# A change to a kernel

A Trainium2 kernel in Tile for eight cores. Each change is traced through the code before it is run; then its result is given, and at the end why.

## The inputs

From the reference program:

~~~python
kernel_name = 'mk_decoder_preln_d1_seqx_r4_003765'
~~~

The reference program's inputs, by name, type and shape, before any split over the cores:

~~~text
x: bfloat16 [4, 1024, 256]
ctx_2048: bfloat16 [4, 64, 512]
L0_attn_w_qkva: bfloat16 [256, 768]
L0_attn_gamma: bfloat16 [256]
L0_xattn_Wq: bfloat16 [256, 1024]
L0_xattn_Wkv: bfloat16 [512, 2048]
L0_xattn_null_kv: bfloat16 [2, 64]
L0_xattn_Wout: bfloat16 [1024, 256]
L0_xattn_ln_scale: bfloat16 [256]
L0_xattn_ln_bias: bfloat16 [256]
L0_ffn_w_gate: bfloat16 [1024, 256]
L0_ffn_w_up: bfloat16 [1024, 256]
L0_ffn_w_down: bfloat16 [256, 1024]
~~~

## The kernel

This version passes the check below. Parts that the changes do not touch are left out, as marked.

~~~python
import concourse.bass as bass
import concourse.tile as tile
from concourse import mybir
from concourse.libnrt import PhysicalAddress, get_dma_mask_from_physical, logical_to_physical_core_id
ALU = mybir.AluOpType
ACTF = mybir.ActivationFunctionType
AX = mybir.AxisListType
ET = mybir.EngineType
BF = mybir.dt.bfloat16
F32 = mybir.dt.float32
F16 = mybir.dt.float16
ALL = ("core_a", "core_b", "hbm")
MAGIC = 12582912.0
def input_shard_spec():
    return {
        "x": (("core_a", "core_b"), None, None),
        "L0_xattn_Wq": (None, ALL),
        "L0_xattn_Wout": (ALL, None),
        "L0_ffn_w_gate": (ALL, None),
        "L0_ffn_w_up": (ALL, None),
        "L0_ffn_w_down": (None, ALL),
    }
def _peers(arm):
    base = arm.logical - arm.logical % 8
    def to(rank):
        ph = logical_to_physical_core_id(base + rank, arm.pa.node_id)
        pa = PhysicalAddress.from_phys(ph, node_id=arm.pa.node_id)
        mask = get_dma_mask_from_physical(arm.pa.phys, ph)
        return dict(pid=pa.pnc, routing_id=pa.rid, dma_engine_mask=mask)
    def frm(rank):
        ph = logical_to_physical_core_id(base + rank, arm.pa.node_id)
        return bin(get_dma_mask_from_physical(ph, arm.pa.phys)).count("1")
    return arm.logical % 8, to, frm
SIM_SAFE = 75.0
Q4_FLOOR = 1e-5 * (1e-5 ** 0.5)
def kernel(tc, ins, outs):
    nc = tc.nc
    V, S, G, T = nc.vector, nc.scalar, nc.gpsimd, nc.tensor
    x = ins["x"]
    def AP(k):
        t = ins[k]
        return t[tuple(slice(None) for _ in t.shape)]
    out = outs[0]
    GROUP = [list(range(8))]
# ... lines 45 to 48 left out
    ):
        def big(name, dt=F32, shape=None):
            return pp.tile(shape or [128, 1024], dt, name=name, tag="big", bufs=2)
        def sm(name, dt=F32, shape=None):
            return pp.tile(shape or [128, 512], dt, name=name, tag="sm", bufs=4)
        def ct(name, shape, dt):
            return cp.tile(shape, dt, name=name)
# ... lines 56 to 58 left out
        S.dma_start(out=xt[:, 4:8], in_=xsrc[:, 4:8])
# ... lines 60 to 81 left out
        wf = ct("wf", [128, 3, 256], BF)
# ... lines 83 to 88 left out
        xo = ct("xo", [128, 4, 256], BF)
        nc.sync.dma_start(out=xo[:], in_=x[0, bass.ds(half * 512, 512)].rearrange("(t p) d -> p t d", p=128))
        lnsb = ct("lnsb", [128, 256], BF)
        lnbb = ct("lnbb", [128, 256], BF)
# ... lines 93 to 99 left out
        ident = ct("ident", [128, 128], BF)
        G.affine_select(out=ident[:], in_=onesb[:], pattern=[[-1, 128]], compare_op=ALU.is_equal, fill=0.0, base=0, channel_multiplier=1)
        eps5 = ct("eps5", [128, 1], F32)
        V.memset(eps5[:], 1e-5)
        nh = ct("nh", [128, 1], F32)
        V.memset(nh[:], -0.5)
        wst = ct("wst", [128, 4], F32)
        m1536 = ct("m1536", [128, 1], F32)
# ... lines 108 to 118 left out
        idenh = ct("idenh", [128, 128], F16)
        G.tensor_copy(idenh[:], ident[:])
        hsel = ct("hsel", [128, 8, 16], BF)
        G.memset(hsel[:], 0.0)
        for R in range(8):
            G.memset(hsel[0:64, R, 2 * R:2 * R + 1], 1.0)
            G.memset(hsel[64:128, R, 2 * R + 1:2 * R + 2], 1.0)
        esel = ct("esel", [16, 8, 128], BF)
        def warm(n, where=None):
            pwm = (where or big)("pwm", F32, [128, 512])
            for _ in range(n):
                T.matmul(pwm[:], lhsT=wrm[:, 0:128], rhs=wrm[:], start=True, stop=True)
        yT = ct("yT", [128, 2, 512], BF)
        av = ct("av", [128, 8, 520], BF)
        wsg = ct("wsg", [128, 8, 4], F32)
        nbg = ct("nbg", [128, 8, 1], F32)
        nst = ct("nst", [128, 1], F32)
        fw = ct("fw", [128, 8, 768], BF)
# ... lines 137 to 141 left out
        ) as cc:
# ... lines 143 to 156 left out
            tv = ct("tv", [128, 8], F32)
            def proj(hf, g):
                d = sm("pqkv%d" % g)
                for c in range(2):
                    T.matmul(d[:], lhsT=wg[:, c, g], rhs=xnT[:, hf, c], start=(c == 0), stop=(c == 1))
                return d
            ALLE = {ET.PE, ET.Activation, ET.DVE, ET.Pool}
            with tc.manual_schedule(engines=ALLE):
# ... lines 165 to 169 left out
                sts = {t: wp.tile([128, 6], F32, name="st1", bufs=6) for t in (0, 1, 2, 4, 5, 6)}
# ... lines 171 to 201 left out
                def kvmm(g):
                    for c in range(4):
                        T.matmul(pk[:, g], lhsT=wkv[:, c, g], rhs=ctxT[:, c], start=(c == 0), stop=(c == 3))
                def kvev(g, dst, scl):
                    for h2 in range(2):
                        ps_ = slice(h2 * 64, h2 * 64 + 64)
                        S.activation(dst[ps_, :, h2, :], pk[ps_, g].rearrange("p (b k) -> p b k", b=4), ACTF.Copy, scale=scl)
                pxs = [sm("px", BF, [128, 2, 512]) for _ in range(2)]
                def xn1(tt):
                    hf, t = tt // 4, tt % 4
                    xn = wp.tile([128, 256], BF, name="xn", bufs=8)
                    V.tensor_scalar(xn[:], xt[:, tt], mv1[:, tt, 0:1], r1[:, tt:tt + 1], ALU.subtract, ALU.mult)
                    for c in range(2):
                        T.transpose(pxs[hf][:, c, t * 128:(t + 1) * 128], xn[:, c * 128:(c + 1) * 128], ident[:])
                kvmm(0)
                for tt in range(4):
# ... lines 218 to 229 left out
                a0 = proj(0, 2)
                S.activation(a_s[:, 0], a0[:], ACTF.Sigmoid)
                kv0 = proj(0, 1)
                for tt in range(5, 8):
                    xn1(tt)
                V.tensor_copy(xnT[:, 1], pxs[1][:])
                V.tensor_tensor_scan(sc[:, 0], a_s[:, 0], kv0[:], 0.0, ALU.mult, ALU.add)
                a1 = proj(1, 2)
                S.activation(a_s[:, 1], a1[:], ACTF.Sigmoid)
# ... lines 239 to 271 left out
                pes = [sm("pe", BF, [16, 4, 128]) for _ in range(2)]
                for g in range(2):
                    for i in range(4):
                        T.transpose(pes[g][:, i], hsel[:, g * 4 + i], ident[:])
                    V.tensor_copy(esel[:, g * 4:g * 4 + 4], pes[g][:])
                cc.wait_inc(s_y, n_y.pop(), acquire=[yT[:]])
                warm(2)
                S.preload_act_table_set("natural_log_exp_and_others")
# ... lines 280 to 289 left out
                def norm2(u):
                    px2 = sm("px2", BF, [128, 2, 256])
                    for i in range(2):
                        t = 2 * u + i
                        x2n = wp.tile([128, 256], BF, name="x2n")
                        V.tensor_scalar(x2n[:], x2[:, t], mv2[:, t, 0:1], r2[:, t:t + 1], ALU.subtract, ALU.mult)
                        for c in range(2):
                            T.transpose(px2[:, c, i * 128:(i + 1) * 128], x2n[:, c * 128:(c + 1) * 128], ident[:])
                    S.copy(x2T[:, :, u * 256:(u + 1) * 256], px2[:])
                def sums():
                    wsp = sm("wsp", F32, [128, 4])
                    T.matmul(wsp[:], lhsT=ones[:], rhs=wsum[:], start=True, stop=True)
                    V.tensor_copy(wst[:], wsp[:])
                    return cc.remote_dma_broadcast_einops(wsg[:], wst[:], remote_sem=s_ws, repeat="R p f -> S p R f")
                def bound():
                    S.activation(sqA[:], snd[:, :, 0, 0:256].rearrange("p b (c j) -> p c b j", c=2), ACTF.Square)
                    S.activation(sqN[:].rearrange("p c h -> p (c h)"), snd[:, 0, 0, 512:516], ACTF.Square)
                def bound2():
                    pnrm = sm("pnrm", F32, [128, 512])
                    for c in range(2):
                        T.matmul(pnrm[:], lhsT=onesb[:], rhs=sqA[:, c].rearrange("p b j -> p (b j)"), start=(c == 0), stop=(c == 1))
                    pnr2 = sm("pnr2", F32, [128, 2])
                    for c in range(2):
                        T.matmul(pnr2[:], lhsT=onesb[:], rhs=sqN[:, c], start=(c == 0), stop=(c == 1))
                    n3 = ct("n3", [128, 3], F32)
                    V.tensor_copy(n3[:, 1:3], pnr2[:])
                    V.tensor_reduce(n3[:, 0:1], pnrm[:], axis=AX.X, op=ALU.max)
                    V.tensor_reduce(nst[:], n3[:], axis=AX.X, op=ALU.max)
                    return cc.remote_dma_broadcast_einops(nbg[:], nst[:], remote_sem=s_nb, repeat="R p f -> S p R f")
# ... lines 319 to 327 left out
                lvs = [wp.tile([128, 2], F32, name="lv2") for _ in range(2)]
                def stats2(u):
                    s2s = [wp.tile([128, 6], F32, name="st2") for _ in range(2)]
                    for i in range(2):
                        V.bn_stats(s2s[i][:], x2[:, 2 * u + i])
                    for i in range(2):
                        V.bn_aggr(mv2[:, 2 * u + i], s2s[i][:])
                    us = slice(2 * u, 2 * u + 2)
                    S.activation(lvs[u][:], mv2[:, us, 1], ACTF.Ln, bias=eps5[:])
                    S.activation(r2[:, us], lvs[u][:], ACTF.Exp, scale=-0.5)
                V.tensor_tensor(x2[:, 0:2], pys[0][:], xo[:, 0:2], ALU.add)
                n_ws = sums()
                stats2(0)
                bound()
                V.tensor_tensor(x2[:, 2:4], pys[1][:], xo[:, 2:4], ALU.add)
                norm2(0)
                cc.wait_inc(s_av, n_av, acquire=[av[:]])
                P = ct("P", [128, 8, 512], BF)
                H = [slice(0, 256), slice(256, 512)]
                def sims(u, R4):
                    pst = big("pst", F32, [128, 4, 256])
                    for i in range(4):
                        R = R4 * 4 + i
                        for c in range(2):
                            T.matmul(pst[:, i], lhsT=av[:, R, c * 128:(c + 1) * 128], rhs=x2T[:, c, H[u]], start=(c == 0), stop=(c == 1))
                    S.activation(P[:, R4 * 4:R4 * 4 + 4, H[u]], pst[:], ACTF.Exp)
                stats2(1)
                sims(0, 0)
                norm2(1)
                n_nb = bound2()
                sims(0, 1)
                for t in range(4):
                    G.tensor_tensor(x2b[:, t], x2[:, t], lnbb[:], ALU.add)
                cc.wait_inc(s_ws, n_ws, acquire=[wsg[:]])
                cc.wait_inc(s_nb, n_nb, acquire=[nbg[:]])
                anul = ct("anul", [128, 2, 16], BF)
                for c in range(2):
                    V.tensor_copy(anul[:, c].rearrange("p (r n) -> p r n", r=8), av[:, :, 512 + 2 * c:514 + 2 * c])
                nsel = ct("nsel", [128, 2, 16], BF)
                for o in range(2):
                    V.tensor_copy(nsel[:, o].rearrange("p (r n) -> p r n", r=8), av[:, :, 516 + 2 * o:518 + 2 * o])
                nbad = ct("nbad", [128, 1], F32)
                V.tensor_reduce(nbad[:], nbg[:].rearrange("p r f -> p f r"), axis=AX.X, op=ALU.max)
                wmean = ct("wmean", [128, 3], F32)
                V.tensor_reduce(wmean[:], wsg[:, :, 0:3].rearrange("p r f -> p f r"), axis=AX.X, op=ALU.add)
                bad = ct("bad", [128, 1], mybir.dt.int32)
                V.tensor_scalar(bad[:], nbad[:], (SIM_SAFE / 16.0) ** 2, None, ALU.is_gt)
                V.tensor_scalar(wmean[:], wmean[:], 1.0 / 262144.0, 1e-5, ALU.mult, ALU.max)
                wsc = ct("wsc", [128, 3], F32)
                V.reciprocal(wsc[:], wmean[:])
                th = ct("th", [128, 3, 256], F16)
                tb = ct("tb", [128, 3, 256], BF)
                for m in range(3):
                    V.tensor_scalar(th[:, m], wf[:, m], wsc[:, m:m + 1], 1536.0, ALU.mult, ALU.add)
                V.tensor_scalar(th[:], th[:], -1536.0, 1.0, ALU.add, ALU.min)
                V.tensor_scalar(tb[:], th[:], -1.0, None, ALU.max)
                Pn = ct("Pn", [16, 512], BF)
                vwn = ct("vwn", [16, 256], BF)
                sims(1, 0)
                sims(1, 1)
                for u in range(2):
                    pnt = sm("pnt", F32, [16, 256])
                    for c in range(2):
                        T.matmul(pnt[:], lhsT=anul[:, c], rhs=x2T[:, c, H[u]], start=(c == 0), stop=(c == 1))
                    S.activation(Pn[:, H[u]], pnt[:], ACTF.Exp)
                pvn = sm("pvn", BF, [16, 256])
                for o in range(2):
                    T.transpose(pvn[:, o * 128:(o + 1) * 128], nsel[:, o], ident[:])
                V.tensor_copy(vwn[:], pvn[:])
                with tc.If(nc.values_load(bad[0:1, 0:1], engines=[ET.PE, ET.DVE, ET.Activation], min_val=0, max_val=1) != 0, preferred_fallthrough_block=False):
                    mT = ct("mT", [16, 512], BF)
                    pmT = sm("pmT", BF, [16, 512])
                    for t in range(4):
                        ps = big("ps")
                        pn = sm("pn", F32, [128, 16])
                        for c in range(2):
                            lt = x2T[:, c, t * 128:(t + 1) * 128]
                            for q in range(2):
                                T.matmul(ps[:, q * 512:(q + 1) * 512], lhsT=lt, rhs=av[:, q * 4:q * 4 + 4, c * 128:(c + 1) * 128], start=(c == 0), stop=(c == 1))
                            T.matmul(pn[:], lhsT=lt, rhs=anul[:, c], start=(c == 0), stop=(c == 1))
                        nmx = wp.tile([128, 16], F32, name="nmx")
                        V.tensor_reduce(nmx[:], ps[:].rearrange("p (h k) -> p h k", h=16), axis=AX.X, op=ALU.max, negate=True)
                        nmb = wp.tile([128, 16], BF, name="nmb")
                        V.scalar_tensor_tensor(nmb[:], pn[:], -1.0, nmx[:], ALU.mult, ALU.min)
                        T.transpose(pmT[:, t * 128:(t + 1) * 128], nmb[:], ident[:])
                    V.tensor_copy(mT[:], pmT[:])
                    for u in range(2):
                        us = slice(u * 256, (u + 1) * 256)
                        pnt = sm("pnt2", F32, [16, 256])
                        for c in range(2):
                            T.matmul(pnt[:], lhsT=anul[:, c], rhs=x2T[:, c, us], start=(c == 0), stop=False)
                        T.matmul(pnt[:], lhsT=ident[0:16, 0:16], rhs=mT[:, us], start=False, stop=True)
                        S.activation(Pn[:, us], pnt[:], ACTF.Exp)
                        for R4 in range(2):
                            pst = big("pst2", F32, [128, 4, 256])
                            for i in range(4):
                                R = R4 * 4 + i
                                for c in range(2):
                                    T.matmul(pst[:, i], lhsT=av[:, R, c * 128:(c + 1) * 128], rhs=x2T[:, c, us], start=(c == 0), stop=False)
                                T.matmul(pst[:, i], lhsT=esel[:, R], rhs=mT[:, us], start=False, stop=True)
                            S.activation(P[:, R4 * 4:R4 * 4 + 4, us], pst[:], ACTF.Exp)
                rT = ct("rT", [16, 512], BF)
                def denom(u):
                    pz = sm("pz", F32, [16, 256])
                    for R in range(8):
                        T.matmul(pz[:], lhsT=hsel[:, R], rhs=P[:, R, H[u]], start=(R == 0), stop=False)
                    T.matmul(pz[:], lhsT=ident[0:16, 0:16], rhs=Pn[:, H[u]], start=False, stop=True)
                    lz = wp.tile([16, 256], F32, name="lz")
                    S.activation(lz[:], pz[:], ACTF.Ln)
                    S.activation(rT[:, H[u]], lz[:], ACTF.Exp, scale=-1.0)
                def bcast(u, R4):
                    pb = big("pb", F32, [128, 4, 256])
                    for i in range(4):
                        T.matmul(pb[:, i], lhsT=esel[:, R4 * 4 + i], rhs=rT[:, H[u]], start=True, stop=True)
                    V.tensor_tensor(P[:, R4 * 4:R4 * 4 + 4, H[u]], P[:, R4 * 4:R4 * 4 + 4, H[u]], pb[:], ALU.mult)
                denom(0)
                denom(1)
                S.preload_act_table_set("silu_and_others")
                fsnd = ct("fsnd", [128, 768], BF)
                pt = sm("pt", BF, [128, 768])
                for m in range(3):
                    for c in range(2):
                        T.transpose(pt[:, (m * 2 + c) * 128:(m * 2 + c + 1) * 128], tb[:, m, c * 128:(c + 1) * 128], ident[:])
                V.tensor_copy(fsnd[:], pt[:])
                n_fw = cc.remote_dma_broadcast_einops(fw[:], fsnd[:], remote_sem=s_fw, repeat="R p f -> S p R f")
                cc.wait_inc(s_fw, n_fw, acquire=[fw[:]])
                V.tensor_tensor(Pn[:, H[0]], Pn[:, H[0]], rT[:, H[0]], ALU.mult)
                bcast(0, 0)
                bcast(0, 1)
                bcast(1, 0)
                warm(2, sm)
                x3 = ct("x3", [128, 4, 256], F32)
                res = ct("res", [128, 4, 256], BF)
                gu = ct("gu", [128, 4, 2], F32)
                gd = ct("gd", [128, 4, 1], F32)
                fl = ct("fl", [128, 4, 1], F32)
                xiT = ct("xiT", [128, 2, 512], BF)
                ssq = ct("ssq", [128, 4], F32)
                r3 = ct("r3", [128, 4], F32)
                sx = ct("sx", [128, 4], F32)
                nm = ct("nm", [128, 4], F32)
                mx = ct("mx", [128, 4], F32)
                s1 = ct("s1", [128, 4], F32)
                vs = ct("vs", [128, 4], F32)
                r4 = ct("r4", [128, 4], F32)
                am = ct("am", [128, 4], F32)
                pos = {}
                def oproj(u):
                    po = sm("po", F32, [128, 2, 256])
                    pos[u] = po
                    for i in range(2):
                        t = 2 * u + i
                        tsl = slice(t * 128, (t + 1) * 128)
                        for R in range(8):
                            T.matmul(po[:, i], lhsT=P[:, R, tsl], rhs=av[:, R, 256:512], start=(R == 0), stop=False)
                        T.matmul(po[:, i], lhsT=Pn[:, tsl], rhs=vwn[:], start=False, stop=True)
                def ln3(u):
                    us = slice(2 * u, 2 * u + 2)
                    for i in range(2):
                        jk = wp.tile([128, 256], BF, name="jk")
                        S.activation(jk[:], pos[u][:, i], ACTF.Square, accum_out=ssq[:, 2 * u + i:2 * u + i + 1])
                    G.tensor_scalar(ssq[:, us], ssq[:, us], 1.0 / 256.0, 1e-6, ALU.mult, ALU.add)
                    G.tensor_tensor(r3[:, us], ssq[:, us], nh[:].to_broadcast([128, 2]), ALU.pow)
                    t1s = [wp.tile([128, 256], F32, name="t1") for _ in range(2)]
                    for i in range(2):
                        t = 2 * u + i
                        V.scalar_tensor_tensor(t1s[i][:], pos[u][:, i], r3[:, t:t + 1], lnsb[:], ALU.mult, ALU.mult)
                    for i in range(2):
                        t = 2 * u + i
                        V.tensor_tensor_reduce(x3[:, t], t1s[i][:], x2b[:, t], 1.0, 0.0, ALU.add, ALU.add, sx[:, t:t + 1])
                    V.tensor_scalar(nm[:, us], sx[:, us], -1.0 / 256.0, None, ALU.mult)
                xcs = {}
                def centre(u):
                    xc = wp.tile([128, 2, 256], F32, name="xc")
                    xcs[u] = xc
                    for i in range(2):
                        S.activation(xc[:, i], x3[:, 2 * u + i], ACTF.Identity, bias=nm[:, 2 * u + i:2 * u + i + 1])
                def sqx(u):
                    us = slice(2 * u, 2 * u + 2)
                    for i in range(2):
                        t = 2 * u + i
                        jk = wp.tile([128, 256], BF, name="jk")
                        S.activation(jk[:], xcs[u][:, i], ACTF.Square, accum_out=vs[:, t:t + 1])
                    G.tensor_scalar(vs[:, us], vs[:, us], 1.0 / 256.0, 1e-5, ALU.mult, ALU.add)
                    G.tensor_tensor(r4[:, us], vs[:, us], nh[:].to_broadcast([128, 2]), ALU.pow)
                    G.tensor_tensor(am[:, us], mx[:, us], r4[:, us], ALU.mult)
                xis = {}
                def quant(u):
                    us = slice(2 * u, 2 * u + 2)
                    V.tensor_reduce(mx[:, us], xcs[u][:], axis=AX.X, op=ALU.max, apply_absolute_value=True)
                    V.tensor_scalar(s1[:, us], mx[:, us], 1.0 / 127.0, Q4_FLOOR / 127.0, ALU.mult, ALU.max)
                    V.reciprocal(s1[:, us], s1[:, us])
                    for i in range(2):
                        xi = wp.tile([128, 256], F16, name="xi", bufs=4)
                        V.tensor_scalar(xi[:], xcs[u][:, i], s1[:, 2 * u + i:2 * u + i + 1], 1536.0, ALU.mult, ALU.add)
                        xis[2 * u + i] = xi
                def scales(u):
                    us = slice(2 * u, 2 * u + 2)
                    V.tensor_scalar(am[:, us], am[:, us], 1e-5, 1.0 / 127.0, ALU.max, ALU.mult)
                    for i in range(2):
                        t = 2 * u + i
                        V.tensor_scalar(gu[:, t], wmean[:, 0:2], am[:, t:t + 1], None, ALU.mult)
                    V.reciprocal(fl[:, us], gu[:, us, 1:2])
                    V.tensor_scalar(fl[:, us], fl[:, us], 1e-5 / 127.0, None, ALU.mult)
                    V.tensor_scalar(gd[:, us], gu[:, us, 1:2], wmean[:, 2:3], None, ALU.mult)
                def xit(u):
                    pxi = sm("pxi", F16, [128, 2, 256])
                    for i in range(2):
                        for c in range(2):
                            T.transpose(pxi[:, c, i * 128:(i + 1) * 128], xis[2 * u + i][:, c * 128:(c + 1) * 128], idenh[:])
                    S.activation(xiT[:, :, H[u]], pxi[:], ACTF.Identity, bias=m1536[:])
                hs, ss, his, hiTs, pgs, pus, sgs = {}, {}, {}, {}, {}, {}, {}
                def proj_mm(t, m):
                    dst = big("pgu")
                    (pgs, pus)[m][t] = dst
                    for q in range(2):
                        for c in range(2):
                            o0 = m * 256 + c * 128
                            T.matmul(dst[:, q * 512:(q + 1) * 512], lhsT=xiT[:, c, t * 128:(t + 1) * 128], rhs=fw[:, q * 4:q * 4 + 4, o0:o0 + 128], start=(c == 0), stop=(c == 1))
                def silu(t):
                    sg = wp.tile([128, 1024], F32, name="sg")
                    sgs[t] = sg
                    S.activation(sg[:], pgs[t][:], ACTF.Silu, scale=gu[:, t, 0:1])
                def hmul(t):
                    h = wp.tile([128, 1024], F32, name="h", bufs=3)
                    hs[t] = h
                    V.tensor_tensor(h[:], sgs[t][:], pus[t][:], ALU.mult)
                    hm = wp.tile([128, 1], F32, name="hm")
                    V.tensor_reduce(hm[:], h[:], axis=AX.X, op=ALU.max, apply_absolute_value=True)
                    si = wp.tile([128, 1], F32, name="si", bufs=4)
                    V.tensor_scalar(si[:], hm[:], 1.0 / 127.0, fl[:, t], ALU.mult, ALU.max)
                    s2 = wp.tile([128, 1], F32, name="s2", bufs=4)
                    V.reciprocal(s2[:], si[:])
                    dq = wp.tile([128, 1], F32, name="dq", bufs=4)
                    V.tensor_scalar(dq[:], si[:], gd[:, t], None, ALU.mult)
                    ss[t] = (s2, dq)
                def quant_h(t):
                    hi = wp.tile([128, 1024], F16, name="hi")
                    his[t] = hi
                    S.activation(hi[:], hs[t][:], ACTF.Copy, scale=ss[t][0][:], bias=1536.0)
                phs = {}
                def trans_h(t):
                    ph = sm("ph", F16, [128, 8, 128])
                    phs[t] = ph
                    for R in range(8):
                        T.transpose(ph[:, R], his[t][:, R * 128:(R + 1) * 128], idenh[:])
                def evac_h(t):
                    hiT = wp.tile([128, 8, 128], BF, name="hiT")
                    hiTs[t] = hiT
                    S.activation(hiT[:], phs[t][:], ACTF.Identity, bias=m1536[:])
                def down(t):
                    pd = sm("pd", F32, [128, 256])
                    for R in range(8):
                        T.matmul(pd[:], lhsT=hiTs[t][:, R], rhs=fw[:, R, 512:768], start=(R == 0), stop=(R == 7))
                    pds[t] = pd
                def resid(t):
                    V.scalar_tensor_tensor(res[:, t], pds[t][:], ss[t][1][:], x3[:, t], ALU.mult, ALU.add)
                pds = {}
                oproj(0)
                bcast(1, 1)
                V.tensor_tensor(Pn[:, H[1]], Pn[:, H[1]], rT[:, H[1]], ALU.mult)
                oproj(1)
                ln3(0)
                centre(0)
                quant(0)
                sqx(0)
                xit(0)
                ln3(1)
                scales(0)
                proj_mm(0, 0)
                proj_mm(0, 1)
                centre(1)
                silu(0)
                quant(1)
                xit(1)
                sqx(1)
                hmul(0)
                scales(1)
                proj_mm(1, 0)
# ... lines 607 to 609 left out
                hmul(1)
                proj_mm(2, 0)
                trans_h(0)
                silu(2)
# ... lines 614 to 638 left out
            for arm in tc.SwitchCoreId([ET.Pool, ET.SP], n=128):
# ... lines 640 to 643 left out
                else:
                    cc.wait_entry_barrier(synchronizes=[])
                    for t in range(4):
                        nc.sync.dma_start(out=ov[:, t, 0], in_=res[:, t])
                        cc.wait_inc(s_fin[t], sum(frm(r) for r in range(1, 8)), acquire=[fin[:, t]])
                        nc.sync.dma_start(out=ov[:, t, 1:8], in_=fin[:, t, 1:8])
~~~

## The check

Each version is built for the chip and then run in the instruction-level simulator with its race detector on. The run must end, and the outputs must be finite and agree with the reference within bounds. A version can fail by a data race, a semaphore race, a deadlock, NaN or inf, wrong values, a read of memory that it has not written, or a refusal by the build. The simulator fills memory that was never written with NaN and refuses most reads of bytes that still belong to an earlier tile. Tile gives a tile its slot at its first write; tiles of one tag take their slots in the order in which the code first writes them, while other ready work may be reordered; a deadlock over slots is found when the kernel is built.

## Change 1, to the kernel above

~~~diff
--- before.py
+++ after.py
@@ -213,6 +213,9 @@
                     V.tensor_scalar(xn[:], xt[:, tt], mv1[:, tt, 0:1], r1[:, tt:tt + 1], ALU.subtract, ALU.mult)
                     for c in range(2):
                         T.transpose(pxs[hf][:, c, t * 128:(t + 1) * 128], xn[:, c * 128:(c + 1) * 128], ident[:])
+                pes = big("pe", BF, [16, 8, 128])
+                for i in range(8):
+                    T.transpose(pes[:, i], hsel[:, i], ident[:])
                 kvmm(0)
                 for tt in range(4):
                     xn1(tt)
@@ -229,9 +232,10 @@
                     G.tensor_copy(nkb[ps_, 1, h2:h2 + 1], nkv[ps_, 1:2])
                 a0 = proj(0, 2)
                 S.activation(a_s[:, 0], a0[:], ACTF.Sigmoid)
-                kv0 = proj(0, 1)
                 for tt in range(5, 8):
                     xn1(tt)
+                kv0 = proj(0, 1)
+                V.tensor_copy(esel[:], pes[:])
                 V.tensor_copy(xnT[:, 1], pxs[1][:])
                 V.tensor_tensor_scan(sc[:, 0], a_s[:, 0], kv0[:], 0.0, ALU.mult, ALU.add)
                 a1 = proj(1, 2)
@@ -269,11 +273,6 @@
                 n_av = cc.remote_dma_broadcast_einops(
                     av[:], snd[:].rearrange("p b h f -> p (b h) f"), remote_sem=s_av, rearrange="R p S f -> S p R f"
                 )
-                pes = [sm("pe", BF, [16, 4, 128]) for _ in range(2)]
-                for g in range(2):
-                    for i in range(4):
-                        T.transpose(pes[g][:, i], hsel[:, g * 4 + i], ident[:])
-                    V.tensor_copy(esel[:, g * 4:g * 4 + 4], pes[g][:])
                 cc.wait_inc(s_y, n_y.pop(), acquire=[yT[:]])
                 warm(2)
                 S.preload_act_table_set("natural_log_exp_and_others")
@@ -335,14 +334,14 @@
                     us = slice(2 * u, 2 * u + 2)
                     S.activation(lvs[u][:], mv2[:, us, 1], ACTF.Ln, bias=eps5[:])
                     S.activation(r2[:, us], lvs[u][:], ACTF.Exp, scale=-0.5)
-                V.tensor_tensor(x2[:, 0:2], pys[0][:], xo[:, 0:2], ALU.add)
-                n_ws = sums()
-                stats2(0)
-                bound()
-                V.tensor_tensor(x2[:, 2:4], pys[1][:], xo[:, 2:4], ALU.add)
-                norm2(0)
-                cc.wait_inc(s_av, n_av, acquire=[av[:]])
                 P = ct("P", [128, 8, 512], BF)
+                Pn = ct("Pn", [16, 512], BF)
+                rT = ct("rT", [16, 512], BF)
+                vwn = ct("vwn", [16, 256], BF)
+                anul = ct("anul", [128, 2, 16], BF)
+                nsel = ct("nsel", [128, 2, 16], BF)
+                bad = ct("bad", [128, 1], mybir.dt.int32)
+                mT = ct("mT", [16, 512], BF)
                 H = [slice(0, 256), slice(256, 512)]
                 def sims(u, R4):
                     pst = big("pst", F32, [128, 4, 256])
@@ -350,83 +349,14 @@
                         R = R4 * 4 + i
                         for c in range(2):
                             T.matmul(pst[:, i], lhsT=av[:, R, c * 128:(c + 1) * 128], rhs=x2T[:, c, H[u]], start=(c == 0), stop=(c == 1))
+                    return pst
+                def exps(u, R4, pst):
                     S.activation(P[:, R4 * 4:R4 * 4 + 4, H[u]], pst[:], ACTF.Exp)
-                stats2(1)
-                sims(0, 0)
-                norm2(1)
-                n_nb = bound2()
-                sims(0, 1)
-                for t in range(4):
-                    G.tensor_tensor(x2b[:, t], x2[:, t], lnbb[:], ALU.add)
-                cc.wait_inc(s_ws, n_ws, acquire=[wsg[:]])
-                cc.wait_inc(s_nb, n_nb, acquire=[nbg[:]])
-                anul = ct("anul", [128, 2, 16], BF)
-                for c in range(2):
-                    V.tensor_copy(anul[:, c].rearrange("p (r n) -> p r n", r=8), av[:, :, 512 + 2 * c:514 + 2 * c])
-                nsel = ct("nsel", [128, 2, 16], BF)
-                for o in range(2):
-                    V.tensor_copy(nsel[:, o].rearrange("p (r n) -> p r n", r=8), av[:, :, 516 + 2 * o:518 + 2 * o])
-                nbad = ct("nbad", [128, 1], F32)
-                V.tensor_reduce(nbad[:], nbg[:].rearrange("p r f -> p f r"), axis=AX.X, op=ALU.max)
-                wmean = ct("wmean", [128, 3], F32)
-                V.tensor_reduce(wmean[:], wsg[:, :, 0:3].rearrange("p r f -> p f r"), axis=AX.X, op=ALU.add)
-                bad = ct("bad", [128, 1], mybir.dt.int32)
-                V.tensor_scalar(bad[:], nbad[:], (SIM_SAFE / 16.0) ** 2, None, ALU.is_gt)
-                V.tensor_scalar(wmean[:], wmean[:], 1.0 / 262144.0, 1e-5, ALU.mult, ALU.max)
-                wsc = ct("wsc", [128, 3], F32)
-                V.reciprocal(wsc[:], wmean[:])
-                th = ct("th", [128, 3, 256], F16)
-                tb = ct("tb", [128, 3, 256], BF)
-                for m in range(3):
-                    V.tensor_scalar(th[:, m], wf[:, m], wsc[:, m:m + 1], 1536.0, ALU.mult, ALU.add)
-                V.tensor_scalar(th[:], th[:], -1536.0, 1.0, ALU.add, ALU.min)
-                V.tensor_scalar(tb[:], th[:], -1.0, None, ALU.max)
-                Pn = ct("Pn", [16, 512], BF)
-                vwn = ct("vwn", [16, 256], BF)
-                sims(1, 0)
-                sims(1, 1)
-                for u in range(2):
+                def nulls(u):
                     pnt = sm("pnt", F32, [16, 256])
                     for c in range(2):
                         T.matmul(pnt[:], lhsT=anul[:, c], rhs=x2T[:, c, H[u]], start=(c == 0), stop=(c == 1))
                     S.activation(Pn[:, H[u]], pnt[:], ACTF.Exp)
-                pvn = sm("pvn", BF, [16, 256])
-                for o in range(2):
-                    T.transpose(pvn[:, o * 128:(o + 1) * 128], nsel[:, o], ident[:])
-                V.tensor_copy(vwn[:], pvn[:])
-                with tc.If(nc.values_load(bad[0:1, 0:1], engines=[ET.PE, ET.DVE, ET.Activation], min_val=0, max_val=1) != 0, preferred_fallthrough_block=False):
-                    mT = ct("mT", [16, 512], BF)
-                    pmT = sm("pmT", BF, [16, 512])
-                    for t in range(4):
-                        ps = big("ps")
-                        pn = sm("pn", F32, [128, 16])
-                        for c in range(2):
-                            lt = x2T[:, c, t * 128:(t + 1) * 128]
-                            for q in range(2):
-                                T.matmul(ps[:, q * 512:(q + 1) * 512], lhsT=lt, rhs=av[:, q * 4:q * 4 + 4, c * 128:(c + 1) * 128], start=(c == 0), stop=(c == 1))
-                            T.matmul(pn[:], lhsT=lt, rhs=anul[:, c], start=(c == 0), stop=(c == 1))
-                        nmx = wp.tile([128, 16], F32, name="nmx")
-                        V.tensor_reduce(nmx[:], ps[:].rearrange("p (h k) -> p h k", h=16), axis=AX.X, op=ALU.max, negate=True)
-                        nmb = wp.tile([128, 16], BF, name="nmb")
-                        V.scalar_tensor_tensor(nmb[:], pn[:], -1.0, nmx[:], ALU.mult, ALU.min)
-                        T.transpose(pmT[:, t * 128:(t + 1) * 128], nmb[:], ident[:])
-                    V.tensor_copy(mT[:], pmT[:])
-                    for u in range(2):
-                        us = slice(u * 256, (u + 1) * 256)
-                        pnt = sm("pnt2", F32, [16, 256])
-                        for c in range(2):
-                            T.matmul(pnt[:], lhsT=anul[:, c], rhs=x2T[:, c, us], start=(c == 0), stop=False)
-                        T.matmul(pnt[:], lhsT=ident[0:16, 0:16], rhs=mT[:, us], start=False, stop=True)
-                        S.activation(Pn[:, us], pnt[:], ACTF.Exp)
-                        for R4 in range(2):
-                            pst = big("pst2", F32, [128, 4, 256])
-                            for i in range(4):
-                                R = R4 * 4 + i
-                                for c in range(2):
-                                    T.matmul(pst[:, i], lhsT=av[:, R, c * 128:(c + 1) * 128], rhs=x2T[:, c, us], start=(c == 0), stop=False)
-                                T.matmul(pst[:, i], lhsT=esel[:, R], rhs=mT[:, us], start=False, stop=True)
-                            S.activation(P[:, R4 * 4:R4 * 4 + 4, us], pst[:], ACTF.Exp)
-                rT = ct("rT", [16, 512], BF)
                 def denom(u):
                     pz = sm("pz", F32, [16, 256])
                     for R in range(8):
@@ -435,107 +365,154 @@
                     lz = wp.tile([16, 256], F32, name="lz")
                     S.activation(lz[:], pz[:], ACTF.Ln)
                     S.activation(rT[:, H[u]], lz[:], ACTF.Exp, scale=-1.0)
-                def bcast(u, R4):
-                    pb = big("pb", F32, [128, 4, 256])
-                    for i in range(4):
-                        T.matmul(pb[:, i], lhsT=esel[:, R4 * 4 + i], rhs=rT[:, H[u]], start=True, stop=True)
-                    V.tensor_tensor(P[:, R4 * 4:R4 * 4 + 4, H[u]], P[:, R4 * 4:R4 * 4 + 4, H[u]], pb[:], ALU.mult)
+                def fallback(u, cond):
+                    with tc.If(cond, preferred_fallthrough_block=False):
+                        pmT = sm("pmT", BF, [16, 256])
+                        for i in range(2):
+                            t = 2 * u + i
+                            ps = big("ps")
+                            pn = sm("pn", F32, [128, 16])
+                            for c in range(2):
+                                lt = x2T[:, c, t * 128:(t + 1) * 128]
+                                for q in range(2):
+                                    T.matmul(ps[:, q * 512:(q + 1) * 512], lhsT=lt, rhs=av[:, q * 4:q * 4 + 4, c * 128:(c + 1) * 128], start=(c == 0), stop=(c == 1))
+                                T.matmul(pn[:], lhsT=lt, rhs=anul[:, c], start=(c == 0), stop=(c == 1))
+                            nmx = wp.tile([128, 16], F32, name="nmx")
+                            V.tensor_reduce(nmx[:], ps[:].rearrange("p (h k) -> p h k", h=16), axis=AX.X, op=ALU.max, negate=True)
+                            nmb = wp.tile([128, 16], BF, name="nmb")
+                            V.scalar_tensor_tensor(nmb[:], pn[:], -1.0, nmx[:], ALU.mult, ALU.min)
+                            T.transpose(pmT[:, i * 128:(i + 1) * 128], nmb[:], ident[:])
+                        V.tensor_copy(mT[:, H[u]], pmT[:])
+                        pnt = sm("pnt2", F32, [16, 256])
+                        for c in range(2):
+                            T.matmul(pnt[:], lhsT=anul[:, c], rhs=x2T[:, c, H[u]], start=(c == 0), stop=False)
+                        T.matmul(pnt[:], lhsT=ident[0:16, 0:16], rhs=mT[:, H[u]], start=False, stop=True)
+                        S.activation(Pn[:, H[u]], pnt[:], ACTF.Exp)
+                        for R4 in range(2):
+                            pst = big("pst2", F32, [128, 4, 256])
+                            for i in range(4):
+                                R = R4 * 4 + i
+                                for c in range(2):
+                                    T.matmul(pst[:, i], lhsT=av[:, R, c * 128:(c + 1) * 128], rhs=x2T[:, c, H[u]], start=(c == 0), stop=False)
+                                T.matmul(pst[:, i], lhsT=esel[:, R], rhs=mT[:, H[u]], start=False, stop=True)
+                            S.activation(P[:, R4 * 4:R4 * 4 + 4, H[u]], pst[:], ACTF.Exp)
+                        denom(u)
+                V.tensor_tensor(x2[:, 0:2], pys[0][:], xo[:, 0:2], ALU.add)
+                stats2(0)
+                V.tensor_tensor(x2[:, 2:4], pys[1][:], xo[:, 2:4], ALU.add)
+                norm2(0)
+                cc.wait_inc(s_av, n_av, acquire=[av[:]])
+                pA0 = sims(0, 0)
+                stats2(1)
+                bound()
+                n_ws = sums()
+                for c in range(2):
+                    V.tensor_copy(anul[:, c].rearrange("p (r n) -> p r n", r=8), av[:, :, 512 + 2 * c:514 + 2 * c])
+                norm2(1)
+                exps(0, 0, pA0)
+                pA1 = sims(0, 1)
+                n_nb = bound2()
+                nulls(0)
+                exps(0, 1, pA1)
+                for o in range(2):
+                    V.tensor_copy(nsel[:, o].rearrange("p (r n) -> p r n", r=8), av[:, :, 516 + 2 * o:518 + 2 * o])
+                cc.wait_inc(s_ws, n_ws, acquire=[wsg[:]])
+                cc.wait_inc(s_nb, n_nb, acquire=[nbg[:]])
+                for t in range(4):
+                    G.tensor_tensor(x2b[:, t], x2[:, t], lnbb[:], ALU.add)
+                wmean = ct("wmean", [128, 3], F32)
+                V.tensor_reduce(wmean[:], wsg[:, :, 0:3].rearrange("p r f -> p f r"), axis=AX.X, op=ALU.add)
+                V.tensor_scalar(wmean[:], wmean[:], 1.0 / 262144.0, 1e-5, ALU.mult, ALU.max)
+                wsc = ct("wsc", [128, 3], F32)
+                V.reciprocal(wsc[:], wmean[:])
+                th = ct("th", [128, 3, 256], F16)
+                tb = ct("tb", [128, 3, 256], BF)
+                for m in range(3):
+                    V.tensor_scalar(th[:, m], wf[:, m], wsc[:, m:m + 1], 1536.0, ALU.mult, ALU.add)
+                nbad = ct("nbad", [128, 1], F32)
+                V.tensor_reduce(nbad[:], nbg[:].rearrange("p r f -> p f r"), axis=AX.X, op=ALU.max)
+                V.tensor_scalar(th[:], th[:], -1536.0, 1.0, ALU.add, ALU.min)
+                V.tensor_scalar(bad[:], nbad[:], (SIM_SAFE / 16.0) ** 2, None, ALU.is_gt)
+                V.tensor_scalar(tb[:], th[:], -1.0, None, ALU.max)
+                pB0 = sims(1, 0)
+                exps(1, 0, pB0)
+                pvn = sm("pvn", BF, [16, 256])
+                for o in range(2):
+                    T.transpose(pvn[:, o * 128:(o + 1) * 128], nsel[:, o], ident[:])
+                V.tensor_copy(vwn[:], pvn[:])
                 denom(0)
-                denom(1)
-                S.preload_act_table_set("silu_and_others")
+                pB1 = sims(1, 1)
+                nulls(1)
                 fsnd = ct("fsnd", [128, 768], BF)
                 pt = sm("pt", BF, [128, 768])
                 for m in range(3):
                     for c in range(2):
                         T.transpose(pt[:, (m * 2 + c) * 128:(m * 2 + c + 1) * 128], tb[:, m, c * 128:(c + 1) * 128], ident[:])
+                exps(1, 1, pB1)
                 V.tensor_copy(fsnd[:], pt[:])
                 n_fw = cc.remote_dma_broadcast_einops(fw[:], fsnd[:], remote_sem=s_fw, repeat="R p f -> S p R f")
-                cc.wait_inc(s_fw, n_fw, acquire=[fw[:]])
-                V.tensor_tensor(Pn[:, H[0]], Pn[:, H[0]], rT[:, H[0]], ALU.mult)
-                bcast(0, 0)
-                bcast(0, 1)
-                bcast(1, 0)
-                warm(2, sm)
+                cond = nc.values_load(bad[0:1, 0:1], engines=[ET.PE, ET.DVE, ET.Activation], min_val=0, max_val=1) != 0
+                fallback(0, cond)
                 x3 = ct("x3", [128, 4, 256], F32)
                 res = ct("res", [128, 4, 256], BF)
                 gu = ct("gu", [128, 4, 2], F32)
                 gd = ct("gd", [128, 4, 1], F32)
                 fl = ct("fl", [128, 4, 1], F32)
-                xiT = ct("xiT", [128, 2, 512], BF)
-                ssq = ct("ssq", [128, 4], F32)
-                r3 = ct("r3", [128, 4], F32)
-                sx = ct("sx", [128, 4], F32)
-                nm = ct("nm", [128, 4], F32)
-                mx = ct("mx", [128, 4], F32)
-                s1 = ct("s1", [128, 4], F32)
-                vs = ct("vs", [128, 4], F32)
-                r4 = ct("r4", [128, 4], F32)
-                am = ct("am", [128, 4], F32)
-                pos = {}
-                def oproj(u):
-                    po = sm("po", F32, [128, 2, 256])
-                    pos[u] = po
-                    for i in range(2):
-                        t = 2 * u + i
-                        tsl = slice(t * 128, (t + 1) * 128)
-                        for R in range(8):
-                            T.matmul(po[:, i], lhsT=P[:, R, tsl], rhs=av[:, R, 256:512], start=(R == 0), stop=False)
-                        T.matmul(po[:, i], lhsT=Pn[:, tsl], rhs=vwn[:], start=False, stop=True)
-                def ln3(u):
-                    us = slice(2 * u, 2 * u + 2)
-                    for i in range(2):
-                        jk = wp.tile([128, 256], BF, name="jk")
-                        S.activation(jk[:], pos[u][:, i], ACTF.Square, accum_out=ssq[:, 2 * u + i:2 * u + i + 1])
-                    G.tensor_scalar(ssq[:, us], ssq[:, us], 1.0 / 256.0, 1e-6, ALU.mult, ALU.add)
-                    G.tensor_tensor(r3[:, us], ssq[:, us], nh[:].to_broadcast([128, 2]), ALU.pow)
-                    t1s = [wp.tile([128, 256], F32, name="t1") for _ in range(2)]
-                    for i in range(2):
-                        t = 2 * u + i
-                        V.scalar_tensor_tensor(t1s[i][:], pos[u][:, i], r3[:, t:t + 1], lnsb[:], ALU.mult, ALU.mult)
-                    for i in range(2):
-                        t = 2 * u + i
-                        V.tensor_tensor_reduce(x3[:, t], t1s[i][:], x2b[:, t], 1.0, 0.0, ALU.add, ALU.add, sx[:, t:t + 1])
-                    V.tensor_scalar(nm[:, us], sx[:, us], -1.0 / 256.0, None, ALU.mult)
-                xcs = {}
-                def centre(u):
-                    xc = wp.tile([128, 2, 256], F32, name="xc")
-                    xcs[u] = xc
-                    for i in range(2):
-                        S.activation(xc[:, i], x3[:, 2 * u + i], ACTF.Identity, bias=nm[:, 2 * u + i:2 * u + i + 1])
-                def sqx(u):
-                    us = slice(2 * u, 2 * u + 2)
-                    for i in range(2):
-                        t = 2 * u + i
-                        jk = wp.tile([128, 256], BF, name="jk")
-                        S.activation(jk[:], xcs[u][:, i], ACTF.Square, accum_out=vs[:, t:t + 1])
-                    G.tensor_scalar(vs[:, us], vs[:, us], 1.0 / 256.0, 1e-5, ALU.mult, ALU.add)
-                    G.tensor_tensor(r4[:, us], vs[:, us], nh[:].to_broadcast([128, 2]), ALU.pow)
-                    G.tensor_tensor(am[:, us], mx[:, us], r4[:, us], ALU.mult)
-                xis = {}
-                def quant(u):
-                    us = slice(2 * u, 2 * u + 2)
-                    V.tensor_reduce(mx[:, us], xcs[u][:], axis=AX.X, op=ALU.max, apply_absolute_value=True)
-                    V.tensor_scalar(s1[:, us], mx[:, us], 1.0 / 127.0, Q4_FLOOR / 127.0, ALU.mult, ALU.max)
-                    V.reciprocal(s1[:, us], s1[:, us])
-                    for i in range(2):
-                        xi = wp.tile([128, 256], F16, name="xi", bufs=4)
-                        V.tensor_scalar(xi[:], xcs[u][:, i], s1[:, 2 * u + i:2 * u + i + 1], 1536.0, ALU.mult, ALU.add)
-                        xis[2 * u + i] = xi
-                def scales(u):
-                    us = slice(2 * u, 2 * u + 2)
-                    V.tensor_scalar(am[:, us], am[:, us], 1e-5, 1.0 / 127.0, ALU.max, ALU.mult)
-                    for i in range(2):
-                        t = 2 * u + i
-                        V.tensor_scalar(gu[:, t], wmean[:, 0:2], am[:, t:t + 1], None, ALU.mult)
-                    V.reciprocal(fl[:, us], gu[:, us, 1:2])
-                    V.tensor_scalar(fl[:, us], fl[:, us], 1e-5 / 127.0, None, ALU.mult)
-                    V.tensor_scalar(gd[:, us], gu[:, us, 1:2], wmean[:, 2:3], None, ALU.mult)
-                def xit(u):
-                    pxi = sm("pxi", F16, [128, 2, 256])
-                    for i in range(2):
-                        for c in range(2):
-                            T.transpose(pxi[:, c, i * 128:(i + 1) * 128], xis[2 * u + i][:, c * 128:(c + 1) * 128], idenh[:])
-                    S.activation(xiT[:, :, H[u]], pxi[:], ACTF.Identity, bias=m1536[:])
+                xiT = ct("xiT", [128, 4, 2, 128], BF)
+                c4 = {k: ct(k, [128, 4], F32) for k in ("ssq", "r3", "sx", "nm", "mx", "s1", "vs", "r4", "am")}
+                one = ct("none", [128, 1], F32)
+                G.memset(one[:], -1.0)
+                pos, xcs, xis = {}, {}, {}
+                def bcast(t):
+                    tsl = slice(t * 128, (t + 1) * 128)
+                    pb = big("pb", F32, [128, 8, 128])
+                    for R in range(8):
+                        T.matmul(pb[:, R], lhsT=esel[:, R], rhs=rT[:, tsl], start=True, stop=True)
+                    V.tensor_tensor(P[:, :, tsl], P[:, :, tsl], pb[:], ALU.mult)
+                def oproj(t):
+                    po = sm("po", F32, [128, 256])
+                    pos[t] = po
+                    tsl = slice(t * 128, (t + 1) * 128)
+                    for R in range(8):
+                        T.matmul(po[:], lhsT=P[:, R, tsl], rhs=av[:, R, 256:512], start=(R == 0), stop=False)
+                    T.matmul(po[:], lhsT=Pn[:, tsl], rhs=vwn[:], start=False, stop=True)
+                def sl(k, t):
+                    return c4[k][:, t:t + 1]
+                def ln3a(t):
+                    jk = wp.tile([128, 256], BF, name="jk")
+                    S.activation(jk[:], pos[t][:], ACTF.Square, accum_out=sl("ssq", t))
+                    G.tensor_scalar(sl("ssq", t), sl("ssq", t), 1.0 / 256.0, 1e-6, ALU.mult, ALU.add)
+                    G.tensor_tensor(sl("r3", t), sl("ssq", t), nh[:], ALU.pow)
+                def ln3b(t):
+                    t1 = wp.tile([128, 256], F32, name="t1")
+                    V.scalar_tensor_tensor(t1[:], pos[t][:], sl("r3", t), lnsb[:], ALU.mult, ALU.mult)
+                    V.tensor_tensor_reduce(x3[:, t], t1[:], x2b[:, t], 1.0, 0.0, ALU.add, ALU.add, sl("sx", t))
+                    V.tensor_scalar(sl("nm", t), sl("sx", t), -1.0 / 256.0, None, ALU.mult)
+                    xc = wp.tile([128, 256], F32, name="xc", bufs=3)
+                    xcs[t] = xc
+                    S.activation(xc[:], x3[:, t], ACTF.Identity, bias=sl("nm", t))
+                def quant(t):
+                    V.tensor_reduce(sl("mx", t), xcs[t][:], axis=AX.X, op=ALU.max, apply_absolute_value=True)
+                    V.tensor_scalar(sl("s1", t), sl("mx", t), 1.0 / 127.0, Q4_FLOOR / 127.0, ALU.mult, ALU.max)
+                    V.reciprocal(sl("s1", t), sl("s1", t))
+                    xi = wp.tile([128, 256], F16, name="xi", bufs=4)
+                    V.tensor_scalar(xi[:], xcs[t][:], sl("s1", t), 1536.0, ALU.mult, ALU.add)
+                    xis[t] = xi
+                def sqx(t):
+                    jk = wp.tile([128, 256], BF, name="jk")
+                    S.activation(jk[:], xcs[t][:], ACTF.Square, accum_out=sl("vs", t))
+                    G.tensor_scalar(sl("vs", t), sl("vs", t), 1.0 / 256.0, 1e-5, ALU.mult, ALU.add)
+                    G.tensor_tensor(sl("r4", t), sl("vs", t), nh[:], ALU.pow)
+                    V.tensor_scalar(sl("am", t), sl("mx", t), sl("r4", t), 1e-5, ALU.mult, ALU.max)
+                    V.tensor_scalar(gu[:, t], wmean[:, 0:2], sl("am", t), 1.0 / 127.0, ALU.mult, ALU.mult)
+                    G.tensor_scalar(gd[:, t], gu[:, t, 1:2], wmean[:, 2:3], None, ALU.mult)
+                    G.tensor_scalar(fl[:, t], gu[:, t, 1:2], 127.0 / 1e-5, None, ALU.mult)
+                    G.tensor_tensor(fl[:, t], fl[:, t], one[:], ALU.pow)
+                def xit(t):
+                    pxi = sm("pxi", F16, [128, 2, 128])
+                    for c in range(2):
+                        T.transpose(pxi[:, c], xis[t][:, c * 128:(c + 1) * 128], idenh[:])
+                    S.activation(xiT[:, t], pxi[:], ACTF.Identity, bias=m1536[:])
                 hs, ss, his, hiTs, pgs, pus, sgs = {}, {}, {}, {}, {}, {}, {}
                 def proj_mm(t, m):
                     dst = big("pgu")
@@ -543,7 +520,7 @@
                     for q in range(2):
                         for c in range(2):
                             o0 = m * 256 + c * 128
-                            T.matmul(dst[:, q * 512:(q + 1) * 512], lhsT=xiT[:, c, t * 128:(t + 1) * 128], rhs=fw[:, q * 4:q * 4 + 4, o0:o0 + 128], start=(c == 0), stop=(c == 1))
+                            T.matmul(dst[:, q * 512:(q + 1) * 512], lhsT=xiT[:, t, c], rhs=fw[:, q * 4:q * 4 + 4, o0:o0 + 128], start=(c == 0), stop=(c == 1))
                 def silu(t):
                     sg = wp.tile([128, 1024], F32, name="sg")
                     sgs[t] = sg
@@ -583,33 +560,51 @@
                 def resid(t):
                     V.scalar_tensor_tensor(res[:, t], pds[t][:], ss[t][1][:], x3[:, t], ALU.mult, ALU.add)
                 pds = {}
+                V.tensor_tensor(Pn[:, H[0]], Pn[:, H[0]], rT[:, H[0]], ALU.mult)
+                bcast(0)
+                bcast(1)
+                denom(1)
                 oproj(0)
-                bcast(1, 1)
+                ln3a(0)
+                fallback(1, cond)
+                S.preload_act_table_set("silu_and_others")
+                bcast(2)
                 V.tensor_tensor(Pn[:, H[1]], Pn[:, H[1]], rT[:, H[1]], ALU.mult)
+                ln3b(0)
                 oproj(1)
-                ln3(0)
-                centre(0)
+                ln3a(1)
+                bcast(3)
                 quant(0)
+                oproj(2)
+                ln3b(1)
+                ln3a(2)
                 sqx(0)
+                oproj(3)
                 xit(0)
-                ln3(1)
-                scales(0)
+                quant(1)
+                ln3a(3)
+                cc.wait_inc(s_fw, n_fw, acquire=[fw[:]])
                 proj_mm(0, 0)
-                proj_mm(0, 1)
-                centre(1)
-                silu(0)
-                quant(1)
                 xit(1)
                 sqx(1)
+                ln3b(2)
+                proj_mm(0, 1)
+                silu(0)
+                proj_mm(1, 0)
+                quant(2)
                 hmul(0)
-                scales(1)
-                proj_mm(1, 0)
+                ln3b(3)
+                xit(2)
+                sqx(2)
                 silu(1)
                 quant_h(0)
                 proj_mm(1, 1)
+                quant(3)
                 hmul(1)
                 proj_mm(2, 0)
                 trans_h(0)
+                xit(3)
+                sqx(3)
                 silu(2)
                 evac_h(0)
                 proj_mm(2, 1)
~~~

### Trace

1. Hunks in order.
 - `pes` becomes one `big` tile [16, 8, 128] BF, transposed before `kvmm(0)`.
 - `kv0 = proj(0, 1)` moves below `xn1(5..7)`; one copy fills `esel`.
 - The two old `sm` `pe` tiles go.
 - `P`, `Pn`, `rT`, `vwn`, `anul`, `nsel`, `bad`, `mT` are created earlier. `sims` is split into `sims`/`exps`; `nulls` and `fallback(u, cond)` are new.
 - The middle is reordered: `s_av` wait before `sums()`, `denom(0)` before the If, the `s_fw` wait far later, `warm(2, sm)` removed.
 - The tail works per 128-token tile: `bcast(t)`, `oproj(t)`, `ln3a/b`, `quant`, `sqx`, `xit`; `xiT` is [128, 4, 2, 128]; `xc` has bufs=3; `one` is new.
 - The last hunk reorders the calls.

2. Early `pes`. Size: 8·128·2 = 2048 bytes per partition, within a `big` slot of 4096. `hsel` and `ident` are written by Pool far above, and PE waits on them. `hsel[:, i]` is [128, 16], its transpose [16, 128]: shapes agree. Each output run is an even 128 elements from a word boundary, the layout in which the Trainium skill says two-byte transposes land in place.

3. Can `pes` block `big`? `pk` takes the other slot at `kvmm(0)`. The V copy that frees `pes` follows only `xn1` arithmetic and earlier evacuations in the printed part, so it does not need a later PE instruction. Lines 171-201 and 218-229 are partly left out; another `big` tile there cannot be judged.

4. `kv0` move. In the printed lines `pxs[1]` and `a0` come before `kv0`, then `a1`. The scan still follows `kv0` and the sigmoid of `a0`; `xnT[:, 0]` is already consumed by `a0`. No name is read early.

5. `big` in the attention part: pA0, pA1, pB0, pB1. With two slots pB0 needs `exps(0, 0, pA0)`, and pB1 needs `exps(0, 1, pA1)`. Both are issued earlier on ScalarE. Does ScalarE wait on a later PE instruction before them? `exps(0, 0)` follows the `norm2(1)` copy, whose transposes precede pA1. `exps(0, 1)` follows the `nulls(0)` Exp, whose matmuls precede pB0. The order is acyclic.

6. `sm` there: pys0, pys1, px2, wsp, px2, pnrm, pnr2, pnt, pvn, pz, pnt, pt. The second px2 needs one of the first four; `pys[0]` was read by the x2 add. pnrm can take `pys[1]`, pnr2 px2, pnt wsp, and so on; each evacuation is issued before the fourth successor. `pt` is 1536 bytes, one bank.

7. Remote waits. `s_av` is now waited for before the `wst` send. Every core sends `av` earlier, so no core needs another's `wst` to deliver `av`. `s_ws` and `s_nb` waits follow both sends. `s_fw` is waited for before `proj_mm(0, 0)`, the first printed reader of `fw`; the send is above `fallback(0)`. Each uses its own semaphore, so increments do not stand in for one another.

8. Values of `denom(0)`. It reads `P[:, :, 0:256]` after `exps(0, 0)` and `exps(0, 1)`, and `Pn[:, 0:256]` after `nulls(0)`. `denom(1)` reads columns 256:512, after `exps(1, 0)`, `exps(1, 1)`, `nulls(1)`. The intervening `bcast(0)`, `bcast(1)` change columns 0:256 only.

9. Fallback. When taken for u=1 it overwrites columns 256:512 of `Pn`, `P` and `rT`; `oproj(0)` uses only 0:128, and `bcast(2)` comes after. For u=0 it precedes the scaling. `mT` is written by `V.tensor_copy(mT[:, H[u]], pmT[:])` before its matmuls and never read outside. Only PE, DVE and Activation appear in the body, the engines of `values_load`. Its tables are Exp and Ln; the silu preload now follows both Ifs.

10. Does a live tile cross the second If? Yes: `po` of `oproj(0)` is read by `ln3b(0)` after it. Inside, `sm` asks for pn, pmT, pn, pnt2, pz, with three slots left. The first pn is freed by `scalar_tensor_tensor`, so pnt2 can use that slot; pz follows freed ones. A strict rotation would put pnt2 onto `po`, but slots come from a free pool, so a freed one serves. Nothing of `big` is live: both `pb` tiles have been multiplied.

11. Tail `sm`: po0, po1, po2, po3. `ln3b(0)` and `ln3b(1)` free two before `xit(0)`, so pxi0 and pxi1 fit; po2 is freed by `ln3b(2)`, po3 by `ln3b(3)`, both before `xit(2)`. Then ph0 and pxi3 have slots.

12. Tail `big`: pb2, pb3, pgu(0,0), pgu(0,1), pgu(1,0), pgu(1,1), pgu(2,0). pgu(1,0) needs `silu(0)`, issued just before; pgu(1,1) needs `hmul(0)`; pgu(2,0) needs `silu(1)`; pgu(2,1) needs `hmul(1)`. Each is above its user. `silu(0)` needs `gu[:, 0]` from `sqx(0)`, well above.

13. Per-tile data. quant(t) precedes sqx(t) for t=0..3, so `mx` is written; ln3b(t) precedes quant(t); xit(t) follows quant(t). The fourth `xc`, in `ln3b(3)`, reuses xc0 after `quant(0)` and `sqx(0)`. `xiT[:, t, c]` is [128, 128], matching its writer [128, 2, 128].

14. Arithmetic. Old `gu` = wmean·max(mx·r4, 1e-5)/127, and the new two operations give the same. `fl` = (gu·127/1e-5)^-1 = (1e-5/127)/gu, as before; `one` holds -1.0, written by Pool before use. Pool already runs `pow` with a float column in `r3`. The new Pool operand `wmean[:, 2:3]` is an SBUF pointer scalar; none of these Pool operands is in PSUM. The Trainium skill says GpSimd may not touch PSUM, and this obeys it.

15. `bcast(t)`: `pb` is 8·128·4 = 4096 bytes, two banks. Each matmul fills 128 columns inside one bank with start and stop, so clearing bits for a later R leaves earlier data intact, as the Trainium skill describes for PSUM. SBUF: `xc` falls from 2048 bytes per buffer to 1024 with three buffers; `one` adds a minor tile.

16. No printed line carries a fault. The riskiest new access is `po` held over `fallback(1)`; the V release of pn inside the body closes it under free-pool allocation. Left-out `big` users near `pes` and builder limits on reusing `cond` remain as risk. The forecast is a pass.

Verdict before the run: it passes the check (chance of passing: 75 in 100).

### Result

The version deadlocked.

~~~text
concourse.bass_interp.DeadlockException: Deadlock detected!
Tile pn_994 (needed by I-991, BassTileConditionalBlock from kernel.py::369) is waiting for a slot of tag 'sm' of pool 'psum' (bufs=4); only 1 of that tag's slots is held (by po_977), but this control-flow block can't start until as many are free as its body uses.
If the tiles on a line above must be live at the same time, raise bufs= for their tag or give some of them another tag.
Core 0, ins I-1066, InstLoadActFuncSet from kernel.py::570 deadlocked waiting for instruction I-991, BassTileConditionalBlock from kernel.py::369 to start in instruction I-1066
Core 0, ins I-1068, InstMatmult from kernel.py::470 deadlocked waiting for instruction I-1065, InstActivation from kernel.py::367 to complete in instruction I-1068
Core 0, ins I-1068, InstMatmult from kernel.py::470 deadlocked waiting for instruction I-991, BassTileConditionalBlock from kernel.py::369 to start in instruction I-1068
Core 0, ins I-1068, InstMatmult from kernel.py::470 deadlocked waiting for instruction I-1040, InstMatmult from kernel.py::396 to start in instruction I-1068
Core 0, ins I-1069, InstMatmult from kernel.py::470 deadlocked waiting for instruction I-1065, InstActivation from kernel.py::367 to complete in instruction I-1069
Core 0, ins I-1069, InstMatmult from kernel.py::470 deadlocked waiting for instruction I-1040, InstMatmult from kernel.py::396 to start in instruction I-1069
Core 0, ins I-1069, InstMatmult from kernel.py::470 deadlocked waiting for instruction I-1068, InstMatmult from kernel.py::470 to start in instruction I-1069
Core 0, ins I-1070, InstMatmult from kernel.py::470 deadlocked waiting for instruction I-1069, InstMatmult from kernel.py::470 to start in instruction I-1070
Core 0, ins I-1070, InstMatmult from kernel.py::470 deadlocked waiting for inst
~~~

## Trying a fix

The message says that `pn_994`, needed by the conditional block I-991, waits for tag `sm` (bufs=4), where only `po_977` holds a slot, and that the block cannot start until as many slots are free as its body uses. The body asks for pmT, pn twice, pnt2 and pz, so it takes all four. The change put `oproj(0)` before `fallback(1, cond)`, while the last reader of its `po`, `ln3b(0)`, stands after it. The block waits for that slot; the reader waits behind the block, as does the table load I-1066. The message is cut at its end. The repair must leave no `sm` tile live at the block. Putting the block directly after `denom(1)` does so, and carries no tile over it. Before `fallback(0, cond)` every `sm` tile printed has its last reader.

~~~diff
--- before.py
+++ after.py
@@ -565,7 +565,7 @@
                 bcast(1)
                 denom(1)
+                fallback(1, cond)
                 oproj(0)
                 ln3a(0)
-                fallback(1, cond)
                 S.preload_act_table_set("silu_and_others")
                 bcast(2)
~~~

At the second block `pz` has its Ln reader above, both `pb` tiles have been multiplied, and no `po` exists, so all four `sm` and both `big` slots can become free. The block rewrites only columns 256:512, and `oproj(0)` reads 0:128, so values stay. No tile or byte is added. The remaining risk is a second fault that the first hid: slots in the tail, the left-out closing lines, or the twice-used `cond`. A pass is likely. Chance of passing: 83 in 100.

The patched version passed the check.

The run confirms that with `oproj(0)` and `ln3a(0)` below `fallback(1, cond)` the check finds no deadlock; the patched version was not run on a chip. The patch cures the fault for the check and gives up their place ahead of the block. "The repair must leave no `sm` tile live" holds for this body only: by the rule below, a body that makes at most three `sm` tiles could start beside `po`. With the body as it is, placing `ln3b(0)` above the block as well would also free the slot of `po`. "carries no tile over it" holds only for PSUM: `P`, `Pn` and `rT` cross.

## Why change 1 failed

The rule comes from the message: a control-flow block starts only when as many slots of a tag are free as its body uses. That use is not the plain count of tiles, since the If body of the kernel before the change makes seven `sm` tiles against `bufs=4` and passes. A demand capped at `bufs` fits the runs. Before the change the If stood above every `oproj`.

On a chip. The build stops while the instructions are being ordered, so no program exists and nothing reaches a chip.

The trace in hindsight. Step 10 went wrong. It named the live `po`, listed the body's tiles and counted "three slots left", then closed with "slots come from a free pool, so a freed one serves". That assumed that a slot freed inside the body can make up for one that is not free when the block is to start, while the slots have to be free at entry. Comparing the body's tiles, up to `bufs`, with the slots free at entry would have shown the fault. Step 16 rested on the same closure when it named the release of `pn` as what closes the risk, so its "No printed line carries a fault" is false too.

Step 7 has a smaller gap: it treats `cc.wait_inc` itself as what holds the `wst` send. By default it executes nothing and holds no engine; this core's later reads and writes of the acquired buffer wait for the count. The `wst` send does come behind the `av` count, but because `sims(0, 0)` reads `av` on PE ahead of the matmul into `wsp`. The step's conclusion, that no core needs another's `wst` for `av`, survives.

To carry over. When a change puts a `tc.If` body between a pool tile's write and its last read, count the tiles of that tag the body makes, up to the tag's `bufs`, against the slots free at the block's entry; reuse inside the body did not help here.
